# A change to a kernel

A Trainium2 kernel in raw Bass. Each change is traced through the code before it is run; then its result is given, and at the end why.

## The inputs

From the reference program:

~~~python
kernel_name = 'mk_flamingo_gated_d2_seqx_r4_0ba456'
~~~

The reference program's inputs, by name, type and shape:

~~~text
x: float32 [4, 512, 512]
ctx_512: float32 [4, 512, 128]
g_xattn: float32 [2]
g_ffn: float32 [2]
L0_xattn_Wq: float32 [128, 128]
L0_xattn_Wk: float32 [128, 128]
L0_xattn_gamma_raw: float32 []
L0_ffn_w_gate: float32 [2048, 512]
L0_ffn_w_up: float32 [2048, 512]
L0_ffn_w_down: float32 [512, 2048]
L1_xattn_Wc: float32 [512, 512]
L1_xattn_bc: float32 [512]
L1_ffn_gate_kernel: float32 [512, 8]
L1_ffn_w0_kernel: float32 [8, 512, 1024]
L1_ffn_w1_kernel: float32 [8, 512, 1024]
L1_ffn_wo_kernel: float32 [8, 1024, 512]
~~~

## The kernel

This version passes the check below. Parts that the changes do not touch are left out, as marked.

~~~python
from contextlib import ExitStack
import concourse.bass as bass
from concourse import mybir
P = 128
NB, S, D = 4, 512, 512
DC = 128
TPB = S // P
NT = NB * TPB
I = 2048
BLK = 32
TOPK = int(S * 0.3)
# ... lines 12 to 18 stand in the diff
CH = 1024
WSCALE = 64.0
# ... lines 21 to 26 left out
SIM_SCALE = 1.0 / (float(DC // 4) ** 0.5 * 4)
# ... lines 28 to 32 left out
F32, BF16, F16 = mybir.dt.float32, mybir.dt.bfloat16, mybir.dt.float16
F8, I32, U32 = mybir.dt.float8e4, mybir.dt.int32, mybir.dt.uint32
AX = mybir.AxisListType.X
def beyond(step, n):
    return not isinstance(step, int) or step > n
def bass_flamingo(nc, x, ctx_512, g_xattn, g_ffn, Wq, Wk, gamma_raw, w_gate, w_up, w_down,
                  Wc, bc, gate_kernel, w0, w1, wo, out):
    with ExitStack() as stack:
        def sb(name, shape, dt):
            return stack.enter_context(nc.sbuf_tensor(name, shape, dt))
        def sem(name):
            return stack.enter_context(nc.semaphore(name))
        PS = stack.enter_context(nc.psum_tensor("PS", [P, 8 * 512], F32))
        bank = [PS[:, i * 512:(i + 1) * 512] for i in range(8)]
        X = sb("X", [P, NT * D], F32)
# ... lines 48 to 50 left out
        ident_h = sb("ident_h", [P, P], F16)
        par = sb("par", [P, 8], F32)
        tg = sb("tg", [P, 8], F32)
        coef = sb("coef", [P, 4], F32)
        stats = sb("stats", [P, NT * 6], F32)
        lnt = sb("lnt", [P, 5, NT], F32)
        vare = sb("vare", [P, NT], F32)
# ... lines 58 to 65 stand in the diff
        id0 = sem("id0"); id_ready = sem("id_ready"); coef_ready = sem("coef_ready")
        ln_stats = sem("ln_stats"); ln_pow = sem("ln_pow"); ln_ready = sem("ln_ready")
# ... lines 68 to 70 left out
        wt_ps = sem("wt_ps"); wt_sb = sem("wt_sb")
        ht_ps = sem("ht_ps"); ht_sb = sem("ht_sb"); qk_ps = sem("qk_ps"); qk_sb = sem("qk_sb")
# ... lines 73 to 79 stand in the diff
        s1 = R3[:, 5632:5648]
        s2 = R3[:, 5648:5664]
# ... lines 82 to 156 left out
        rm_done = sem("rm_done")
        st_ps = sem("st_ps"); exp_done = sem("exp_done"); pv_ps = sem("pv_ps"); sx_done = sem("sx_done"); sx_step = sem("sx_step")
# ... lines 159 to 170 stand in the diff
        LG = R2[:, 2560:2688]
# ... lines 172 to 187 stand in the diff
        wraw_in = [sem(f"wraw_in{k}") for k in range(RING)]
        cut_hi = sem("cut_hi"); cut_lo = sem("cut_lo"); gk_in = sem("gk_in")
        dz_ready = sem("dz_ready"); dhi = sem("dhi"); dlo = sem("dlo"); dzt_ps = sem("dzt_ps")
        dzt_sb = sem("dzt_sb")
        lg_ps = sem("lg_ps"); lg_sb = sem("lg_sb"); rstep = sem("rstep"); gap = sem("gap")
        gap_exp = sem("gap_exp")
# ... lines 194 to 206 stand in the diff
                engine.sem_inc(s, 1)
        def sp_load(sp):
            sp.dma_start(C[:, :].rearrange("p (b t d) -> p b t d", b=NB, t=TPB),
# ... lines 210 to 212 left out
            sp.dma_start(par[:, 0:2], g_xattn.partition_broadcast(P)).then_inc(par_in, 16)
            sp.dma_start(par[:, 2:4], g_ffn.partition_broadcast(P)).then_inc(par_in, 16)
            sp.dma_start(par[:, 4:5], gamma_raw.partition_broadcast(P)).then_inc(par_in, 16)
# ... lines 216 to 218 left out
        def pool_consts(pool):
# ... lines 220 to 222 left out
            nc.gpsimd.affine_select(out=ident[:], in_=ident[:], compare_op=ALU.not_equal, fill=1.0, base=0,
                                    pattern=[[-1, P]], channel_multiplier=1).then_inc(id0, 1)
            pool.wait_ge(id0, 3)
            nc.gpsimd.tensor_copy(ident_b[:], ident[:]).then_inc(id_ready, 1)
            nc.gpsimd.tensor_copy(ident_h[:], ident[:]).then_inc(id_ready, 1)
        def dve_moments(v, t):
            nc.vector.bn_stats(stats[:, bass.ds(t * 6, 6)], X[:, bass.ds(t * D, D)]).then_inc(ln_stats, 1)
        def ln_tiles(part):
            return slice(NT - 1, NT) if part else slice(0, NT - 1)
        def dve_ln_var(v, n, part):
            half, c, at = stats[:, :].rearrange("p (t k) -> p k t", k=6), ln_tiles(part), (2 * n + part) * 6
# ... lines 234 to 253 left out
        def pe_a(pe):
# ... lines 255 to 259 left out
            def turn(b):
                if b > 1:
                    pe.wait_ge(ht_sb, b - 1)
                for t in range(TPB):
                    mm = nc.tensor.transpose(bank[b % 2][:, t * P:(t + 1) * P],
                                             C[:, (b * TPB + t) * DC:(b * TPB + t + 1) * DC], ident[:])
                mm.then_inc(ht_ps, 1)
# ... lines 267 to 305 left out
        def act_a(act):
# ... lines 307 to 321 left out
            def similarity(b):
                for tile in range(b * TPB, (b + 1) * TPB):
                    act.wait_ge(sim_ps, tile + 1)
                    nc.scalar.activation(SIM[:, tile * S:(tile + 1) * S], bank[4 + tile % TPB], ACT.Copy,
                                         scale=SIM_SCALE).then_inc(sim_sb, 1)
# ... lines 327 to 353 left out
        def pe_search(pe):
            pe.wait_ge(id_ready, 2)
            pe.wait_ge(sim_sb, NT)
            for h in range(HALVES + 2):
                def fold(tiles, weight):
                    lo, hi = tiles
# ... lines 360 to 690 left out
            def body(i, first=False, last=False):
                chain(i, 0, i * 18 + 12)
                v.wait_ge(ib_ready, i * 2 + 1)
                if not first:
                    finish(i - 1)
                chain(i, 1, i * 18 + 18)
                v.wait_ge(ib_ready, i * 2 + 2)
                if not last:
                    prep(i + 2, i * 18 + 24)
                    v.wait_ge(zb_ready, i + 3)
# ... lines 701 to 734 left out
            def turn(i, half):
                h = 2 * i + half
                pe.wait_ge(ib_ready, h + 1)
                if beyond(h, 0):
                    pe.wait_ge(it_sb, h)
                for c in range(8):
                    mm = nc.tensor.transpose(bank[4].bitcast(BF16)[:, c * P:(c + 1) * P],
                                             bib[:, c * P:(c + 1) * P], ident_b[:])
                mm.then_inc(it_ps, 1)
            def down(i, half):
                pe.wait_ge(it_sb, 2 * i + half + 1)
                if half == 0 and beyond(i, 0):
                    pe.wait_ge(x2_done, i)
                for c in range(8):
                    k = half * 8 + c
                    mm = nc.tensor.matmul(bank[5], bit2[:, c * P:(c + 1) * P], WDT[:, k * D:(k + 1) * D],
                                          start=(k == 0), stop=(k == 15))
                mm.then_inc(down_ps if half else down_half, 1)
# ... lines 753 to 785 left out
            def zcopy(i, b):
                act.wait_ge(zt_ps, i + 1)
                if beyond(i, 1):
                    act.wait_ge(gu_ps, 8 * i - 8)
                nc.scalar.copy(bzt[b], bank[6].bitcast(BF16)[:, 0:512]).then_inc(zt_sb, 1)
# ... lines 791 to 805 left out
            def body(i, b, last=False):
                if not last:
                    norm(i + 2)
                silu(i, 1)
                icopy(i, 0)
                zcopy(i + 1, 1 - b)
                silu(i + 1, 0)
                icopy(i, 1)
# ... lines 814 to 857 left out
            def low(i):
                v.wait_ge(qhi, i + 1)
                v.wait_ge(cz_ready, i + 1)
                nc.vector.tensor_tensor(twins(qs, 1), doubled(cz), twins(qs, 0), ALU.subtract).then_inc(qlo, 1)
# ... lines 862 to 957 left out
        def act_c(act):
            def high(i):
                act.wait_ge(qlo, i)
                act.wait_ge(qt_ps, i * 2)
                xt = X[:, i * D:(i + 1) * D]
                nc.scalar.activation(twins(qs, 0), doubled(xt), ACT.Identity, bias=nmr[:, i:i + 1],
                                     scale=rstd[:, i:i + 1]).then_inc(qhi, 1)
                nc.scalar.activation(cz, xt, ACT.Identity, bias=nmr[:, i:i + 1],
                                     scale=rstd[:, i:i + 1]).then_inc(cz_ready, 1)
# ... lines 967 to 1024 left out
        def pe_c(pe):
# ... lines 1026 to 1031 left out
            def scores(n):
# ... lines 1033 to 1036 left out
                at = i // TPB * 2048 + h // 4 * 512
# ... lines 1038 to 1042 left out
            def scores_t(k):
# ... lines 1044 to 1048 left out
                at = i // TPB * 2048 + g * 512 + c * P
# ... lines 1050 to 1052 left out
            def values(k):
# ... lines 1054 to 1057 left out
                at = (i // TPB * TPB + c) * DC + g * HD
# ... lines 1059 to 1104 left out
            for i in range(NT):
                for s in range(NH):
# ... lines 1107 to 1121 left out
                    if s == 4 and i:
                        if i + 2 < NT:
                            pe.wait_ge(qt_sb, 2 * i + 6)
                        elif i > 1:
                            pe.wait_ge(wc_used, i - 1)
# ... lines 1127 to 1145 left out
            pe.wait_ge(wc_used, NT - 1)
            sums(NT - 1)
            sums_turn(NT - 1)
            spread_turn(NT - 1)
# ... lines 1150 to 1169 stand in the diff
            pool.wait_ge(const_step, 2)
            nc.gpsimd.affine_select(out=upper[:], in_=upper[:], compare_op=ALU.is_gt, fill=0.0, base=0,
                                    pattern=[[1, P]], channel_multiplier=-1).then_inc(const_step, 1)
            nc.gpsimd.iota(iot[:, 0:128], pattern=[[0, NT], [1, NE]], base=0, channel_multiplier=0).then_inc(const_step, 1)
            pool.wait_ge(const_step, 4)
        def pool_route_tables(pool):
            pool.wait_ge(dhi, NT)
# ... lines 1177 to 1189 stand in the diff
            def prep(i, b):
                if beyond(i, 1):
                    v.wait_ge(dzt_ps, i - 1)
                    v.wait_ge(dlo, i - 1)
                    v.wait_ge(dhi, i - 1)
                nc.vector.tensor_scalar(dz[b], X[:, bass.ds(i * D, D)], rstd[:, bass.ds(i, 1)], nmr[:, bass.ds(i, 1)],
                                        ALU.mult, ALU.add).then_inc(dz_ready, 1)
# ... lines 1197 to 1203 stand in the diff
                nc.vector.tensor_copy(LG[:, bass.ds(i * NE, NE)], bank[2 + b][:, 0:NE]).then_inc(lg_sb, 1)
            prep(0, 0)
# ... lines 1206 to 1219 left out
            def after(ins):
                step[0] += 1
                ins.then_inc(rstep, 1)
                v.wait_ge(rstep, step[0])
            e_of, far_e, eq, pen, oh1, oh2, l2 = rt(0), rt(4), rt(5), rt(6), rt(7), rt(8), rt(9)
            m1, m2, i1 = rt(10, 16), rt(10)[:, 16:32], rt(10)[:, 32:48]
# ... lines 1226 to 1234 stand in the diff
                after(nc.vector.tensor_tensor(te(eq), te(src), over_e(m), ALU.is_equal))
                after(nc.vector.scalar_tensor_tensor(out=pen, in0=eq, scalar=-100.0, in1=far_e, op0=ALU.mult, op1=ALU.add))
                after(nc.vector.tensor_reduce(i1, te(pen), AX, ALU.min))
# ... lines 1238 to 1241 left out
            nc.vector.tensor_tensor(dgap, m2, m1, ALU.subtract).then_inc(gap, 1)
# ... lines 1243 to 1251 left out
            for k in (1, 2, 4, 8):
                after(nc.vector.tensor_copy(other[:, 0:k * NE], cur[:, 0:k * NE]))
# ... lines 1254 to 1263 stand in the diff
                after(nc.vector.tensor_tensor(o[:, k:NE], a[:, k:NE], a[:, 0:NE - k], ALU.add))
                a, o = o, (cs2 if o is cs else cs)
            after(nc.vector.tensor_tensor(pos, cur, tot, ALU.subtract))
# ... lines 1267 to 1270 left out
            for k, oh in enumerate((oh1, oh2)):
                after(nc.vector.tensor_tensor(pick, pos, oh, ALU.mult))
# ... lines 1273 to 1290 stand in the diff
                    act.wait_ge(lg_ps, i)
                nc.scalar.copy(dzt[b], bank[b]).then_inc(dzt_sb, 1)
# ... lines 1293 to 1301 left out
            nc.scalar.activation(rt(10)[:, 64:80], rt(10)[:, 48:64], ACT.Exp).then_inc(gap_exp, 1)
        def pe_route(pe):
            pe.wait_ge(gk_in, 16)
            def turn(i, b):
                pe.wait_ge(dz_ready, i + 1)
                if beyond(i, 1):
                    pe.wait_ge(dzt_sb, i - 1)
                for k in range(4):
                    mm = nc.tensor.transpose(bank[b][:, k * P:(k + 1) * P], dz[b][:, k * P:(k + 1) * P], ident[:])
                mm.then_inc(dzt_ps, 1)
            def logits(i, b):
# ... lines 1313 to 1318 left out
                mm.then_inc(lg_ps, 1)
# ... lines 1320 to 1328 left out
            nc.tensor.matmul(bank[2][:, 0:P], upper[:], rt(11), start=True, stop=True).then_inc(count_ps, 1)
            nc.tensor.matmul(bank[3][:, 0:P], ones[:], rt(11), start=True, stop=True).then_inc(count_ps, 1)
# ... lines 1331 to 1592 stand in the diff
            pool_linear(pool)
            pool_b_weights(pool)
            pool_ln(pool, 1)
            pool_ln(pool, 2)
            pool_sums(pool)
# ... lines 1598 to 1604 stand in the diff
            act_a(act)
# ... lines 1606 to 1621 left out
        def _(v):
            count_from_one(v, lg_sb)
            dve_a(v)
# ... lines 1625 to 1632 stand in the diff
def kernel(**inputs):
# ... lines 1634 to 1649 left out
~~~

## The check

Each version is built for the chip and then run in the instruction-level simulator with its race detector on. The run must end, and the outputs must be finite and agree with the reference within bounds. A version can fail by a data race, a semaphore race, a deadlock, NaN or inf, wrong values, a read of memory that it has not written, or a refusal by the build. The simulator fills memory that was never written with NaN and refuses most reads of bytes that still belong to an earlier tile. The race detector takes semaphore waits and drains, with what follows from them, as order. Queue order serves between TensorE's matmuls and transposes, except in the row-tile case below; on another engine it does not order a compute instruction's write after an earlier compute instruction's read, whatever the distance. It also counts as data races, when nothing orders them, two engines on one PSUM bank and 32-partition quadrant, reads included; two matmuls from different row tiles of one tiling mode into one bank and quadrant; and two Pool instructions in which different Q7 cores both read or both write the same 16 partitions, the cores being counted from each operand's start partition. A wait on an engine's compute instruction covers its earlier compute instructions. Most reads of SBUF or PSUM bytes last written under another tensor's name are refused, padding included.

## Change 1, to the kernel above

~~~diff
--- before.py
+++ after.py
@@ -12,7 +12,8 @@
 NH, HD = 16, 32
 NG = 4
 NE, MLP = 8, 1024
-SLOT = 256
+SLOT = 128
+ROW = 2 * D + 4
 NSLOT = (2 * NT * P - NE) // SLOT + NE
 RING = 6
 NCH = 12
@@ -58,8 +59,9 @@
         mhalf = sb("mhalf", [P, NT], F32)
         rstd = sb("rstd", [P, NT], F32)
         nmr = sb("nmr", [P, NT], F32)
-        R1 = sb("R1", [P, 16384], F32)
-        R2 = sb("R2", [P, 12288], F32)
+        R12 = sb("R12", [P, 28672], F32)
+        R1 = R12[:, 0:16384]
+        R2 = R12[:, 16384:28672]
         R3 = sb("R3", [P, 8192], F32)
         wring = sb("wring", [P, 4 * CH], F32)
         x_in = sem("x_in"); c_in = sem("c_in"); w_in = sem("w_in"); par_in = sem("par_in")
@@ -73,7 +75,6 @@
         sim_ps = sem("sim_ps"); sim_sb = sem("sim_sb"); sig_sb = sem("sig_sb")
         a_ready = sem("a_ready")
         at_ps = sem("at_ps"); x1_done = sem("x1_done"); lin = sem("lin")
-        stored = sem("stored")
         HT, QT, KT = ([R3[:, 1024 * k + 512 * n:1024 * k + 512 * n + 512] for n in range(2)] for k in range(3))
         WQK = R3[:, 5120:5376]
         WT = R3[:, 5376:5632]
@@ -159,12 +160,13 @@
         sum_ps = sem("sum_ps"); rs_done = sem("rs_done"); onorm = sem("onorm")
         wc_ps = sem("wc_ps"); wc_used = sem("wc_used"); cot_hi = sem("cot_hi"); cot_lo = sem("cot_lo")
         smo_sb = sem("smo_sb"); smt_ps = sem("smt_ps"); rsp_sb = sem("rsp_sb"); rst_ps = sem("rst_ps"); rcp_sb = sem("rcp_sb")
-        XS = nc.dram_tensor("slot_rows", [NSLOT * SLOT, 2 * D], F16)
-        YS = nc.dram_tensor("slot_out", [NSLOT * SLOT, D], F32)
-        zeros = R2[:, 8192:8192 + D].bitcast(F16)
+        XS = nc.dram_tensor("slot_rows", [NSLOT * SLOT, ROW], F16)
+        zeros = R2[:, 8192:8192 + ROW // 2]
+        rows_out = out.rearrange("b s d -> (b s) d")
         upper = sb("upper", [P, P], F32)
         ones = sb("ones", [P, P], F32)
-        ZHL = R1[:, 0:8192].bitcast(F16)
+        ZHL = R1[:, 0:NT * ROW // 2].bitcast(F16)
+        tags = R1[:, 0:NT * ROW // 2].rearrange("p (t n) -> p n t", t=NT)[:, D:D + 2]
         GK = R2[:, 0:32]
         dz = [R2[:, 512 + 512 * n:1024 + 512 * n] for n in range(2)]
         dzt = [R2[:, 1536 + 512 * n:2048 + 512 * n] for n in range(2)]
@@ -172,16 +174,25 @@
         rt = lambda n, w=128: R2[:, 3072 + 128 * n:3072 + 128 * n + w]
         wts = sb("wts", [P, 2, NT], F32)
         posi = sb("posi", [P, 2 * NT], I32)
-        slot_expert = sb("slot_expert", [P, 24], I32)
         iot = sb("iot", [P, 24 * 8], I32)
-        WSL = [R2[:, 0:12288].bitcast(F16), R1[:, 0:12288].bitcast(F16)]
-        ZT = [R1[:, 12288 + 1024 * n:13312 + 1024 * n].bitcast(F16) for n in range(2)]
-        zin = [R1[:, 14336 + 1024 * n:15360 + 1024 * n].bitcast(F16) for n in range(2)]
-        IH = R3[:, 0:1024].bitcast(F16)
-        IL = R3[:, 1024:2048].bitcast(F16)
-        SL = [R3[:, 2048 + 512 * n:2560 + 512 * n] for n in range(2)]
-        IT = [R3[:, 3072 + 512 * n:3584 + 512 * n] for n in range(2)]
-        ysb = [R3[:, 4096 + 1024 * n:5120 + 1024 * n] for n in range(2)]
+        WBIG = R12[:, :].bitcast(F16)
+        EVEN, ODD = 32768, 0
+        ZT = [R1[:, 12288 + 512 * n:12800 + 512 * n].bitcast(F16) for n in range(2)]
+        zin = [R1[:, 13312 + 516 * n:13312 + 516 * n + ROW // 2] for n in range(2)]
+        SIDX = R1[:, 14400:14440].bitcast(I32)
+        SWT = R1[:, 14440:14480]
+        slot_f = R1[:, 14520:14560]
+        slot_expert = R1[:, 14560:14600].bitcast(I32)
+        slot_place = R1[:, 14600:14640].bitcast(I32)
+        slots_upto = R1[:, 14640:14648].bitcast(I32)
+        turns = R1[:, 14648:14656]
+        SL = [R3[:, 512 * n:512 + 512 * n] for n in range(2)]
+        U = [R3[:, 1024 + 512 * n:1536 + 512 * n] for n in range(2)]
+        IT = [R3[:, 2048 + 512 * n:2560 + 512 * n] for n in range(2)]
+        IH = [R3[:, 3072 + 256 * n:3328 + 256 * n].bitcast(F16) for n in range(2)]
+        IL = [R3[:, 3584 + 256 * n:3840 + 256 * n].bitcast(F16) for n in range(2)]
+        ITT = [R3[:, 4096 + 512 * n:4608 + 512 * n].bitcast(F16) for n in range(2)]
+        ysb = [R3[:, 5120 + 512 * n:5632 + 512 * n] for n in range(2)]
         raw = ([wring[:, k * CH:(k + 1) * CH] for k in range(4)]
                + [R3[:, 6144 + k * CH:6144 + (k + 1) * CH] for k in range(2)])
         zero_set = sem("zero_set"); xs_zero = sem("xs_zero"); const_step = sem("const_step")
@@ -194,13 +205,11 @@
         count_ps = sem("count_ps"); placed = sem("placed"); routed = sem("routed")
         scattered = sem("scattered")
         zin_in = [sem(f"zin_in{n}") for n in range(2)]
-        slz_ps = sem("slz_ps"); slz_act = sem("slz_act"); slz_dve = sem("slz_dve"); h_ps = sem("h_ps")
-        sl_sb = sem("sl_sb"); it32 = sem("it32"); ih_sb = sem("ih_sb"); il_sb = sem("il_sb")
-        y_ps = sem("y_ps")
-        d_ps = sem("d_ps")
-        y_act = sem("y_act"); y_dve = sem("y_dve"); y_out = [sem(f"y_out{n}") for n in range(2)]
-        gathered = [sem(f"gathered{t}") for t in range(NT // 2)]
-        half_added = sem("half_added"); x4_done = sem("x4_done")
+        slz_ps = sem("slz_ps"); slz_act = sem("slz_act"); h_ps = sem("h_ps")
+        sl_sb = sem("sl_sb"); u_sb = sem("u_sb"); it32 = sem("it32"); ih_sb = sem("ih_sb"); il_sb = sem("il_sb")
+        it_turned = sem("it_turned"); itt_sb = sem("itt_sb"); d_ps = sem("d_ps")
+        tagged = sem("tagged"); y_sb = sem("y_sb")
+        x3_out = sem("x3_out"); added = sem("added")
         block = stack.enter_context(nc.Block())
         def count_from_one(engine, *sems):
             for s in sems:
@@ -1150,20 +1159,14 @@
             pe.wait_ge(rcp_sb, NT)
             project(NT - 1)
         def sp_zero(sp):
-            sp.wait_ge(zero_set, 1)
+            sp.wait_ge(zero_set, 2)
             sp.dma_start(XS[:, :].rearrange("(p r) n -> p r n", p=P),
-                         zeros.unsqueeze(1).broadcast_to([P, NSLOT * SLOT // P, 2 * D])).then_inc(xs_zero, 16)
-        def chunk_place(w, c):
-            at = (c % 4) * 6 * CH + (c // 4) * 2 * CH
-            return w[:, at:at + CH], w[:, at + CH:at + 2 * CH]
-        def act_cut(act, s, n, c):
-            act.wait_ge(wraw_in[c % RING], s * 32 + (c // RING) * 16 + 16)
-            nc.scalar.activation(chunk_place(WSL[n], c)[0], raw[c % RING], ACT.Copy, scale=WSCALE).then_inc(cut_hi, 1)
-        def dve_cut(v, s, n, c):
-            hi, lo = chunk_place(WSL[n], c)
-            v.wait_ge(cut_hi, s * NCH + c + 1)
-            nc.vector.scalar_tensor_tensor(out=lo, in0=raw[c % RING], scalar=WSCALE, in1=hi, op0=ALU.mult,
-                                           op1=ALU.subtract).then_inc(cut_lo, 1)
+                         zeros.bitcast(F16).unsqueeze(1).broadcast_to([P, NSLOT * SLOT // P, ROW])).then_inc(xs_zero, 16)
+        def chunk_place(e, c):
+            at = (ODD if e % 2 else EVEN) + (c % 4) * 6 * CH + (c // 4) * 2 * CH
+            return WBIG[:, at:at + CH], WBIG[:, at + CH:at + 2 * CH]
+        def chunk_landed(engine, e, c):
+            engine.wait_ge(wraw_in[c % RING], (e * NCH + c) // RING * 16 + 16)
         def pool_d_consts(pool):
             nc.gpsimd.memset(ones[:], 1.0).then_inc(const_step, 1)
             nc.gpsimd.memset(upper[:], 1.0).then_inc(const_step, 1)
@@ -1177,13 +1180,17 @@
             pool.wait_ge(lg_sb, 2)
             nc.gpsimd.tensor_copy(rt(0), iot[:, 0:128]).then_inc(const_step, 1)
             pool.wait_ge(const_step, 5)
-            nc.gpsimd.iota(iot[:, 0:64], pattern=[[0, NE], [SLOT, 8]], base=0, channel_multiplier=0).then_inc(const_step, 1)
+            nc.gpsimd.iota(iot[:, 0:128], pattern=[[0, NE], [SLOT, 16]], base=0, channel_multiplier=0).then_inc(const_step, 1)
             pool.wait_ge(const_step, 6)
-            nc.gpsimd.tensor_copy(rt(1, 64), iot[:, 0:64]).then_inc(const_step, 1)
-            pool.wait_ge(const_step, 7)
-            nc.gpsimd.iota(iot[:, 0:192], pattern=[[1, 24], [0, NE]], base=0, channel_multiplier=0).then_inc(const_step, 1)
+            nc.gpsimd.tensor_copy(rt(1), iot[:, 0:128]).then_inc(const_step, 1)
+            nc.gpsimd.iota(rt(29, 320).bitcast(I32), pattern=[[1, 40], [0, NE]], base=0, channel_multiplier=0).then_inc(const_step, 1)
             pool.wait_ge(const_step, 8)
-            nc.gpsimd.tensor_copy(rt(2, 192), iot[:, 0:192]).then_inc(const_step, 1)
+            nc.gpsimd.tensor_copy(rt(26, 320), rt(29, 320).bitcast(I32)).then_inc(const_step, 1)
+            nc.gpsimd.iota(iot[:, 128:144], pattern=[[P, NT]], base=0, channel_multiplier=1).then_inc(const_step, 1)
+            nc.gpsimd.memset(turns, 1.0).then_inc(const_step, 1)
+            pool.wait_ge(const_step, 11)
+            nc.gpsimd.memset(turns.rearrange("p (a b) -> p a b", b=2)[:, :, 1], -1.0).then_inc(const_step, 1)
+            nc.gpsimd.tensor_copy(tags[:, 0], iot[:, 128:144]).then_inc(const_step, 1)
         def dve_route(v):
             dve_ln_scale(v, 3)
             v.wait_ge(ln_ready, 4)
@@ -1197,7 +1204,7 @@
             def low(i, b):
                 v.wait_ge(dhi, i + 1)
                 v.wait_ge(dz_ready, i + 1)
-                nc.vector.tensor_tensor(ZHL[:, bass.ds(i * 1024 + 512, 512)], dz[b], ZHL[:, bass.ds(i * 1024, 512)],
+                nc.vector.tensor_tensor(ZHL[:, bass.ds(i * ROW + 512, 512)], dz[b], ZHL[:, bass.ds(i * ROW, 512)],
                                         ALU.subtract).then_inc(dlo, 1)
             def logits(i, b):
                 v.wait_ge(lg_ps, i + 2)
@@ -1226,9 +1233,9 @@
             dgap, egap, den = rt(10)[:, 48:64], rt(10)[:, 64:80], rt(10)[:, 80:96]
             both, pre, tot, inc, inc2 = rt(11), rt(12), rt(13), rt(14), rt(15)
             cmp, ns, cs, cs2, pos, pick, posf = rt(16), rt(18, 8), rt(18)[:, 8:16], rt(18)[:, 16:24], rt(19), rt(20), rt(21, 32)
-            cmp3, ef = rt(22, 192), rt(24, 24)
+            cmp3, par = rt(22, 320), rt(25, 40)
             v.wait_ge(lg_sb, NT + 1)
-            v.wait_ge(const_step, 9)
+            v.wait_ge(const_step, 13)
             after(nc.vector.tensor_scalar(far_e, e_of, 100.0, None, ALU.add))
             for src, m, oh in ((LG, m1, oh1), (l2, m2, oh2)):
                 after(nc.vector.tensor_reduce(m, te(src), AX, ALU.max))
@@ -1254,10 +1261,11 @@
                 after(nc.vector.tensor_tensor(other[:, k * NE:], cur[:, k * NE:], cur[:, 0:P - k * NE], ALU.add))
                 cur, other = other, (inc2 if other is inc else inc)
             total = cur[:, (NT - 1) * NE:]
-            c3 = cmp[:, 0:64].rearrange("p (e j) -> p e j", j=8)
-            after(nc.vector.tensor_tensor(c3, total.unsqueeze(2).broadcast_to([P, NE, 8]),
-                                          rt(1, 64).rearrange("p (e j) -> p e j", j=8), ALU.is_gt))
+            c3 = cmp.rearrange("p (e j) -> p e j", j=16)
+            after(nc.vector.tensor_tensor(c3, total.unsqueeze(2).broadcast_to([P, NE, 16]),
+                                          rt(1).rearrange("p (e j) -> p e j", j=16), ALU.is_gt))
             after(nc.vector.tensor_reduce(ns, c3, AX, ALU.add))
+            after(nc.vector.tensor_scalar(ns, ns, 1.0, None, ALU.max))
             a, o = ns, cs
             for k in (1, 2, 4):
                 after(nc.vector.tensor_copy(o[:, 0:k], a[:, 0:k]))
@@ -1273,18 +1281,22 @@
                 after(nc.vector.tensor_reduce(posf[:, k * NT:(k + 1) * NT], te(pick), AX, ALU.add))
             nc.vector.tensor_copy(posi[:], posf).then_inc(placed, 1)
             s3 = cmp3.rearrange("p (s e) -> p s e", e=NE)
-            after(nc.vector.tensor_tensor(s3, a.unsqueeze(1).broadcast_to([P, 24, NE]),
-                                          rt(2, 192).rearrange("p (s e) -> p s e", e=NE), ALU.is_le))
-            after(nc.vector.tensor_reduce(ef, s3, AX, ALU.add))
-            after(nc.vector.tensor_scalar(ef, ef, float(NE - 1), None, ALU.min))
-            nc.vector.tensor_copy(slot_expert[:], ef).then_inc(routed, 1)
+            after(nc.vector.tensor_tensor(s3, a.unsqueeze(1).broadcast_to([P, 40, NE]),
+                                          rt(26, 320).rearrange("p (s e) -> p s e", e=NE), ALU.is_le))
+            after(nc.vector.tensor_reduce(slot_f, s3[:, :, 0:NE - 1], AX, ALU.add))
+            after(nc.vector.tensor_tensor(s3, s3, turns.unsqueeze(1).broadcast_to([P, 40, NE]), ALU.mult))
+            after(nc.vector.tensor_reduce(par, s3[:, :, 0:NE - 1], AX, ALU.add))
+            after(nc.vector.tensor_scalar(par, par, float(ODD - EVEN), float(EVEN), ALU.mult, ALU.add))
+            after(nc.vector.tensor_copy(slot_place, par))
+            after(nc.vector.tensor_copy(slots_upto, a))
+            nc.vector.tensor_copy(slot_expert, slot_f).then_inc(routed, 1)
         def act_route(act):
             act.wait_ge(wct_ps, 4)
             act.dma_start(GK.rearrange("p (k e) -> p k e", e=NE),
                           gate_kernel.rearrange("(k p) e -> p k e", p=P)).then_inc(gk_in, 16)
             def high(i, b):
                 act.wait_ge(dz_ready, i + 1)
-                nc.scalar.copy(ZHL[:, bass.ds(i * 1024, 512)], dz[b]).then_inc(dhi, 1)
+                nc.scalar.copy(ZHL[:, bass.ds(i * ROW, 512)], dz[b]).then_inc(dhi, 1)
             def zcopy(i, b):
                 act.wait_ge(dzt_ps, i + 1)
                 if beyond(i, 1):
@@ -1331,262 +1343,264 @@
         def pool_scatter(pool):
             pool.wait_ge(placed, 1)
             pool.wait_ge(xs_zero, 16)
-            for t in range(NT):
-                for k in range(2):
+            for k in range(2):
+                if k:
+                    pool.wait_ge(scattered, NT * 16)
+                nc.gpsimd.tensor_copy(tags[:, 1], wts[:, k, :]).then_inc(tagged, 1)
+                pool.wait_ge(tagged, k + 1)
+                for t in range(NT):
                     c = k * NT + t
                     nc.gpsimd.indirect_dma_start(
                         out=XS[:, :], out_offset=bass.IndirectOffsetOnAxis(ap=posi[:, c:c + 1], axis=0),
-                        in_=ZHL[:, t * 1024:(t + 1) * 1024], in_offset=None).then_inc(scattered, 16)
-        def sp_slots(sp):
-            w0_c = w0.rearrange("e (k p) m -> (e k) p m", p=P)
-            w1_c = w1.rearrange("e (k p) m -> (e k) p m", p=P)
-            wo_c = wo.rearrange("e (k c p) m -> (e k) p c m", p=P, c=2)
-            def expert_of(s):
-                return sp.value_load(slot_expert[0:1, bass.ds(s, 1)], min_val=0, max_val=NE - 1)
-            def load(e, s, c):
-                if beyond(s, 0) or c >= RING:
-                    sp.wait_ge(cut_lo, s * NCH + c - RING + 1)
-                r = c % RING
-                if c < 8:
-                    sp.dma_start(raw[r], (w0_c if c < 4 else w1_c)[bass.ds(e * 4 + c % 4, 1)].rearrange(
-                        "a p m -> p (a m)")).then_inc(wraw_in[r], 16)
-                else:
-                    sp.dma_start(raw[r].rearrange("p (c m) -> p c m", c=2),
-                                 wo_c[bass.ds(e * 4 + c % 4, 1)].rearrange("a p c m -> p (a c) m")).then_inc(wraw_in[r], 16)
-            def rows(s, n):
-                sp.dma_start(zin[n].rearrange("p (t n) -> p t n", t=2),
-                             XS[bass.ds(s * SLOT, SLOT), :].rearrange("(t p) n -> p t n", p=P)).then_inc(zin_in[n], 16)
-            def store(s, n):
-                sp.wait_ge(y_act, s + 1)
-                sp.wait_ge(y_dve, s + 1)
-                sp.dma_start(YS[bass.ds(s * SLOT, SLOT), :].rearrange("(t p) n -> p t n", p=P),
-                             ysb[n].rearrange("p (t n) -> p t n", t=2)).then_inc(y_out[n], 16)
-            sp.wait_ge(routed, 1)
-            e = expert_of(0)
-            for c in range(NCH):
-                load(e, 0, c)
-            sp.wait_ge(scattered, 2 * NT * 16)
-            rows(0, 0)
-            rows(1, 1)
-            e = expert_of(1)
-            for c in range(NCH):
-                load(e, 1, c)
-            def turn(s, n):
-                e = expert_of(s)
-                for c in range(6):
-                    load(e, s, c)
-                store(s - 2, n)
-                sp.wait_ge(slz_ps, s - 1)
-                rows(s, n)
-                for c in range(6, NCH):
-                    load(e, s, c)
-            with sp.Fori(2, NSLOT - 1, 2) as s:
-                turn(s, 0)
-                turn(s + 1, 1)
-            turn(NSLOT - 1, 0)
-            store(NSLOT - 2, 1)
-            store(NSLOT - 1, 0)
+                        in_=ZHL[:, t * ROW:(t + 1) * ROW], in_offset=None).then_inc(scattered, 16)
+        def sp_x3(sp):
+            sp.wait_ge(wc_used, NT)
+            for b in range(NB):
+                sp.dma_start(out[b].rearrange("(t p) d -> p t d", p=P),
+                             X[:, b * TPB * D:(b + 1) * TPB * D].rearrange("p (t d) -> p t d", t=TPB)).then_inc(x3_out, 16)
+        def sp_experts(sp):
+            sp.wait_ge(lg_ps, 2)
+            for e in range(NE):
+                for c in range(NCH):
+                    n = e * NCH + c
+                    if n >= RING:
+                        sp.wait_ge(cut_lo, n - RING + 1)
+                    r = c % RING
+                    if c < 8:
+                        sp.dma_start(raw[r], (w0 if c < 4 else w1)[e, (c % 4) * P:(c % 4 + 1) * P, :]).then_inc(wraw_in[r], 16)
+                    else:
+                        sp.dma_start(raw[r].rearrange("p (c m) -> p c m", c=2),
+                                     wo[e, (c % 4) * 2 * P:(c % 4 + 1) * 2 * P, :].rearrange(
+                                         "(c p) m -> p c m", p=P)).then_inc(wraw_in[r], 16)
+        PARTS = ((0, 0), (0, 1), (1, 0))
         def pe_slots(pe):
+            def weights(place, at):
+                return WBIG[:, bass.ds(place + at, 512)]
             def zturn(s, n):
                 pe.wait_ge(zin_in[n], (s - n) * 8 + 16)
                 pe.wait_ge(slz_act, s)
-                pe.wait_ge(slz_dve, s)
-                for hl in range(2):
-                    for k in range(4):
-                        for t in range(2):
-                            at = t * 1024 + hl * 512 + k * P
-                            mm = nc.tensor.transpose(bank[4 + hl].bitcast(F16)[:, k * SLOT + t * P:k * SLOT + (t + 1) * P],
-                                                     zin[n][:, at:at + P], ident_h[:])
+                for c in range(8):
+                    mm = nc.tensor.transpose(bank[5].bitcast(F16)[:, c * P:(c + 1) * P],
+                                             zin[n].bitcast(F16)[:, c * P:(c + 1) * P], ident_h[:])
                 mm.then_inc(slz_ps, 1)
-            def hidden(s, n, j):
-                if j == 0:
-                    pe.wait_ge(cut_lo, s * NCH + 8)
-                    pe.wait_ge(slz_act, s + 1)
-                    pe.wait_ge(slz_dve, s + 1)
-                if beyond(s, 0) or j >= 2:
-                    pe.wait_ge(it32, s * 4 + j - 1)
-                w, z = WSL[n], ZT[n]
-                for m in range(2):
-                    c = 2 * j + m
-                    for g in range(2):
-                        for k in range(4):
-                            for pw, pz in ((0, 0), (0, 1), (1, 0)):
-                                at = k * 6 * CH + g * 2 * CH + pw * CH + c * P
-                                mm = nc.tensor.matmul(bank[2 * (j % 2) + m][:, g * SLOT:(g + 1) * SLOT], w[:, at:at + P],
-                                                      z[:, pz * 1024 + k * SLOT:pz * 1024 + (k + 1) * SLOT],
-                                                      start=(k == 0 and pw == 0 and pz == 0),
-                                                      stop=(k == 3 and pw == 1))
-                mm.then_inc(h_ps, 1)
-            def down(s, n, j):
-                pe.wait_ge(il_sb, s * 4 + j + 1)
-                pe.wait_ge(cut_lo, s * NCH + 8 + j + 1)
-                if j == 0:
-                    pe.wait_ge(y_act, s)
-                    pe.wait_ge(y_dve, s)
-                w = WSL[n]
-                for m in range(2):
-                    c = 2 * j + m
-                    for t in range(2):
-                        for src, pw in ((IH, 0), (IL, 0), (IH, 1)):
-                            at = (c // 2) * 6 * CH + 4 * CH + pw * CH + (c % 2) * D
-                            mm = nc.tensor.matmul(bank[6 + t], src[:, c * SLOT + t * P:c * SLOT + (t + 1) * P],
-                                                  w[:, at:at + D], start=(c == 0 and src is IH and pw == 0),
-                                                  stop=(c == 7 and pw == 1))
-                mm.then_inc(y_ps if j == 3 else d_ps, 1)
-            def body(s, n, last):
-                hidden(s, n, 1)
-                down(s, n, 0)
+            def hidden(s, n, half, place, steps):
+                for i in steps:
+                    g, k, (pw, pz) = i // 12, i % 12 // 3, PARTS[i % 3]
+                    if i % 12 == 0 and beyond(s, 0):
+                        pe.wait_ge(u_sb if g else sl_sb, s * 2 + half - 1)
+                    at = k * 6 * CH + g * 2 * CH + pw * CH + half * 512
+                    mm = nc.tensor.matmul(bank[2 * half + g], ZT[n][:, (4 * pz + k) * P:(4 * pz + k + 1) * P],
+                                          weights(place, at), start=(i % 12 == 0), stop=(i % 12 == 11))
+                    if i % 12 == 11:
+                        mm.then_inc(h_ps, 1)
+            def turn(s, half):
+                pe.wait_ge(il_sb, s * 2 + half + 1)
+                if beyond(s, 0):
+                    pe.wait_ge(itt_sb, s * 2 + half - 1)
+                for c in range(8):
+                    src = (IL if c // 4 else IH)[half]
+                    mm = nc.tensor.transpose(bank[6 + half].bitcast(F16)[:, c * P:(c + 1) * P],
+                                             src[:, c % 4 * P:(c % 4 + 1) * P], ident_h[:])
+                mm.then_inc(it_turned, 1)
+            def down(s, half, place):
+                pe.wait_ge(itt_sb, s * 2 + half + 1)
+                if half == 0 and beyond(s, 0):
+                    pe.wait_ge(y_sb, s)
+                for i in range(12):
+                    c, (pw, pz) = half * 4 + i // 3, PARTS[i % 3]
+                    at = (c // 2) * 6 * CH + 4 * CH + pw * CH + (c % 2) * D
+                    mm = nc.tensor.matmul(bank[4], ITT[half][:, (4 * pz + c % 4) * P:(4 * pz + c % 4 + 1) * P],
+                                          weights(place, at), start=(half == 0 and i == 0), stop=(half == 1 and i == 11))
+                mm.then_inc(d_ps, 1)
+            def slot(s, n, expert, place, before, last):
+                pe.wait_ge(slz_act, s + 1)
+                pe.wait_ge(cut_lo, expert * NCH + 8)
+                hidden(s, n, 0, place, range(0, 16))
+                if before is not None:
+                    turn(s - 1, 1)
+                hidden(s, n, 0, place, range(16, 24))
+                if before is not None:
+                    down(s - 1, 1, before)
+                hidden(s, n, 1, place, range(0, 16))
+                turn(s, 0)
+                hidden(s, n, 1, place, range(16, 24))
                 if not last:
                     zturn(s + 1, 1 - n)
-                hidden(s, n, 2)
-                down(s, n, 1)
-                hidden(s, n, 3)
-                down(s, n, 2)
-                if not last:
-                    hidden(s + 1, 1 - n, 0)
-                down(s, n, 3)
+                pe.wait_ge(cut_lo, expert * NCH + 12)
+                down(s, 0, place)
+            def expert_of(s):
+                return pe.value_load(slot_expert[0:1, bass.ds(s, 1)], min_val=0, max_val=NE - 1)
+            def place_of(s):
+                return pe.value_load(slot_place[0:1, bass.ds(s, 1)], min_val=0, max_val=EVEN)
             pe.wait_ge(routed, 1)
             zturn(0, 0)
-            hidden(0, 0, 0)
-            body(0, 0, False)
-            body(1, 1, False)
-            with pe.Fori(2, NSLOT - 1, 2) as s:
-                body(s, 0, False)
-                body(s + 1, 1, False)
-            body(NSLOT - 1, 0, True)
-        def two(ap):
-            return ap.rearrange("p (m c) -> p m c", m=2)
+            slot(0, 0, 0, EVEN, None, False)
+            before = EVEN
+            for s in (1, 2):
+                place = place_of(s)
+                slot(s, s % 2, expert_of(s), place, before, False)
+                before = place
+            with pe.Fori(3, NSLOT - 4, 2) as s:
+                before, place = place_of(s - 1), place_of(s)
+                slot(s, 1, expert_of(s), place, before, False)
+                after = place_of(s + 1)
+                slot(s + 1, 0, expert_of(s + 1), after, place, False)
+            before = place_of(NSLOT - 5)
+            for s in range(NSLOT - 4, NSLOT):
+                place = place_of(s)
+                slot(s, s % 2, expert_of(s), place, before, s == NSLOT - 1)
+                before = place
+            turn(NSLOT - 1, 1)
+            down(NSLOT - 1, 1, before)
         def act_slots(act):
-            def zcopy(s, n):
+            def first_cut(c):
+                chunk_landed(act, 0, c)
+                nc.scalar.activation(chunk_place(0, c)[0], raw[c % RING], ACT.Copy, scale=WSCALE).then_inc(cut_hi, 1)
+            def rows(s, n):
+                act.dma_start(zin[n].bitcast(F16), XS[bass.ds(s * SLOT, SLOT), :]).then_inc(zin_in[n], 16)
+            def zcopy(s, n, more):
                 act.wait_ge(slz_ps, s + 1)
                 if beyond(s, 1):
                     act.wait_ge(h_ps, s * 4 - 4)
-                nc.scalar.copy(ZT[n][:, 0:1024], bank[4].bitcast(F16)).then_inc(slz_act, 1)
-            def cuts(s, n, cs):
-                for c in cs:
-                    act_cut(act, s, n, c)
-            def pair(s, j, cut=None):
-                b, q = j % 2, s * 4 + j
-                act.wait_ge(h_ps, q + 1)
-                if beyond(q, 1):
-                    act.wait_ge(it32, q - 1)
-                nc.scalar.activation(two(SL[b]), two(PS[:, 1024 * b:1024 * b + 1024])[:, :, 0:SLOT], ACT.Silu,
-                                     scale=1.0 / WSCALE).then_inc(sl_sb, 1)
-                if cut:
-                    cuts(*cut, (3 * j,))
-                act.wait_ge(it32, q + 1)
-                act.wait_ge(y_ps, s)
-                nc.scalar.copy(IH[:, 512 * j:512 * j + 512], IT[b]).then_inc(ih_sb, 1)
-                if cut:
-                    cuts(*cut, (3 * j + 1, 3 * j + 2))
-            def out_copy(s, n):
-                act.wait_ge(y_ps, s + 1)
+                nc.scalar.copy(ZT[n], bank[5].bitcast(F16)).then_inc(slz_act, 1)
+                if more:
+                    act.wait_ge(tagged, s * 2 + 4)
+                    rows(s + 2, n)
+            def gate(s, half):
+                act.wait_ge(h_ps, s * 4 + 2 * half + 1)
+                if beyond(s, 0):
+                    act.wait_ge(it32, s * 2 + half - 1)
+                nc.scalar.activation(SL[half], bank[2 * half], ACT.Silu, scale=1.0 / WSCALE).then_inc(sl_sb, 1)
+            def up(s, half):
+                act.wait_ge(h_ps, s * 4 + 2 * half + 2)
+                nc.scalar.activation(U[half], bank[2 * half + 1], ACT.Copy, scale=1.0 / WSCALE).then_inc(u_sb, 1)
+            def high(s, half):
+                act.wait_ge(it32, s * 2 + half + 1)
+                if beyond(s, 0):
+                    act.wait_ge(it_turned, s * 2 + half - 1)
+                nc.scalar.copy(IH[half], IT[half]).then_inc(ih_sb, 1)
+            def turned(s, half):
+                act.wait_ge(it_turned, s * 2 + half + 1)
+                if beyond(s, 0):
+                    act.wait_ge(d_ps, s * 2 + half - 1)
+                nc.scalar.copy(ITT[half], bank[6 + half].bitcast(F16)).then_inc(itt_sb, 1)
+            def weigh(s, n):
+                act.wait_ge(d_ps, s * 2 + 2)
+                act.wait_ge(tagged, s * 2 + 4)
                 if beyond(s, 1):
-                    act.wait_ge(y_out[n], (s - n) * 8)
-                nc.scalar.copy(ysb[n][:, 0:512], bank[6]).then_inc(y_act, 1)
-            def body(s, n, left):
-                for j in range(1, 4):
-                    pair(s, j, (s + 1, 1 - n) if left else None)
-                    if left and j == 2:
-                        zcopy(s + 1, 1 - n)
-                out_copy(s, n)
-                if left:
-                    pair(s + 1, 0, (s + 2, n) if left > 1 else None)
-            cuts(0, 0, range(NCH))
-            zcopy(0, 0)
-            pair(0, 0, (1, 1))
-            body(0, 0, 3)
-            body(1, 1, 3)
-            with act.Fori(2, NSLOT - 3, 2) as s:
-                body(s, 0, 3)
-                body(s + 1, 1, 3)
-            body(NSLOT - 3, 0, 2)
-            body(NSLOT - 2, 1, 1)
-            body(NSLOT - 1, 0, 0)
-        def dve_slots(v):
-            def zcopy(s, n):
-                v.wait_ge(slz_ps, s + 1)
-                if beyond(s, 1):
-                    v.wait_ge(h_ps, s * 4 - 4)
-                nc.vector.tensor_copy(ZT[n][:, 1024:2048], bank[5].bitcast(F16)).then_inc(slz_dve, 1)
-            def pair(s, j, cut=None):
-                b, q = j % 2, s * 4 + j
-                v.wait_ge(sl_sb, q + 1)
-                if beyond(q, 1):
-                    v.wait_ge(ih_sb, q - 1)
-                    v.wait_ge(il_sb, q - 1)
-                nc.vector.scalar_tensor_tensor(out=two(IT[b]), in0=two(PS[:, 1024 * b:1024 * b + 1024])[:, :, SLOT:512],
-                                               scalar=1.0 / WSCALE, in1=two(SL[b]), op0=ALU.mult,
-                                               op1=ALU.mult).then_inc(it32, 1)
-                if cut:
-                    dve_cut(v, *cut, 3 * j)
-                v.wait_ge(ih_sb, q + 1)
-                v.wait_ge(it32, q + 1)
-                v.wait_ge(y_ps, s)
-                nc.vector.tensor_tensor(IL[:, 512 * j:512 * j + 512], IT[b], IH[:, 512 * j:512 * j + 512],
-                                        ALU.subtract).then_inc(il_sb, 1)
-                if cut:
-                    dve_cut(v, *cut, 3 * j + 1)
-                    dve_cut(v, *cut, 3 * j + 2)
-            def out_copy(s, n):
-                v.wait_ge(y_ps, s + 1)
-                if beyond(s, 1):
-                    v.wait_ge(y_out[n], (s - n) * 8)
-                nc.vector.tensor_copy(ysb[n][:, 512:1024], bank[7]).then_inc(y_dve, 1)
-            def body(s, n, left):
-                for j in range(1, 4):
-                    pair(s, j, (s + 1, 1 - n) if left else None)
-                    if left and j == 2:
-                        zcopy(s + 1, 1 - n)
-                out_copy(s, n)
-                if left:
-                    pair(s + 1, 0, (s + 2, n) if left > 1 else None)
+                    act.wait_ge(added, (s - 1) * 16)
+                nc.scalar.activation(ysb[n], bank[4], ACT.Copy, scale=SWT[:, bass.ds(s, 1)]).then_inc(y_sb, 1)
+            def slot(s, n, first, last, more):
+                gate(s, 0)
+                if not first:
+                    turned(s - 1, 1)
+                up(s, 0)
+                high(s, 0)
+                if not first:
+                    weigh(s - 1, 1 - n)
+                gate(s, 1)
+                turned(s, 0)
+                up(s, 1)
+                if not last:
+                    zcopy(s + 1, 1 - n, more)
+                high(s, 1)
+            act.wait_ge(routed, 1)
             for c in range(NCH):
-                dve_cut(v, 0, 0, c)
-            zcopy(0, 0)
-            pair(0, 0, (1, 1))
-            body(0, 0, 3)
-            body(1, 1, 3)
-            with v.Fori(2, NSLOT - 3, 2) as s:
-                body(s, 0, 3)
-                body(s + 1, 1, 3)
-            body(NSLOT - 3, 0, 2)
-            body(NSLOT - 2, 1, 1)
-            body(NSLOT - 1, 0, 0)
-        def pool_gather(pool):
-            pool.wait_ge(y_out[0], (NSLOT + 1) // 2 * 16)
-            pool.wait_ge(y_out[1], NSLOT // 2 * 16)
-            for t in range(NT):
-                for k in range(2):
-                    nc.gpsimd.indirect_dma_start(
-                        out=R1[:, (2 * t + k) * D:(2 * t + k + 1) * D], out_offset=None, in_=YS[:, :],
-                        in_offset=bass.IndirectOffsetOnAxis(ap=posi[:, k * NT + t:k * NT + t + 1], axis=0)
-                    ).then_inc(gathered[t // 2], 16)
-        def dve_combine(v):
-            for t in range(NT):
-                xt = X[:, t * D:(t + 1) * D]
-                v.wait_ge(gathered[t // 2], 64)
-                nc.vector.scalar_tensor_tensor(out=xt, in0=R1[:, 2 * t * D:(2 * t + 1) * D], scalar=wts[:, 0, t:t + 1],
-                                               in1=xt, op0=ALU.mult, op1=ALU.add).then_inc(half_added, 1)
-                v.wait_ge(half_added, t + 1)
-                nc.vector.scalar_tensor_tensor(out=xt, in0=R1[:, (2 * t + 1) * D:(2 * t + 2) * D],
-                                               scalar=wts[:, 1, t:t + 1], in1=xt, op0=ALU.mult,
-                                               op1=ALU.add).then_inc(x4_done, 1)
+                first_cut(c)
+            act.wait_ge(scattered, 2 * NT * 16)
+            rows(0, 0)
+            rows(1, 1)
+            zcopy(0, 0, True)
+            for s in range(3):
+                slot(s, s % 2, s == 0, False, True)
+            with act.Fori(3, NSLOT - 4, 2) as s:
+                slot(s, 1, False, False, True)
+                slot(s + 1, 0, False, False, True)
+            for s in range(NSLOT - 4, NSLOT):
+                slot(s, s % 2, False, s == NSLOT - 1, s + 3 < NSLOT)
+            turned(NSLOT - 1, 1)
+            weigh(NSLOT - 1, 0)
+        def dve_experts(v):
+            def high(e, c):
+                chunk_landed(v, e, c)
+                nc.vector.tensor_scalar(chunk_place(e, c)[0], raw[c % RING], WSCALE, None, ALU.mult).then_inc(cut_hi, 1)
+            def low(e, c):
+                hi, lo = chunk_place(e, c)
+                chunk_landed(v, e, c)
+                v.wait_ge(cut_hi, e * NCH + c + 1)
+                nc.vector.scalar_tensor_tensor(out=lo, in0=raw[c % RING], scalar=WSCALE, in1=hi, op0=ALU.mult,
+                                               op1=ALU.subtract).then_inc(cut_lo, 1)
+            for c in range(NCH):
+                low(0, c)
+            v.wait_ge(scattered, 2 * NT * 16)
+            for e in range(1, NE):
+                if e > 1:
+                    slots = v.value_load(slots_upto[0:1, e - 2:e - 1], min_val=1, max_val=NSLOT)
+                    v.wait_ge(d_ps, slots * 2)
+                high(e, 0)
+                for c in range(1, NCH):
+                    high(e, c)
+                    low(e, c - 1)
+                low(e, NCH - 1)
+        def pool_slots(pool):
+            def tag(s):
+                z = zin[s % 2]
+                pool.wait_ge(zin_in[s % 2], s // 2 * 16 + 16)
+                nc.gpsimd.tensor_copy(SIDX[:, s:s + 1], z[:, D:D + 1]).then_inc(tagged, 1)
+                nc.gpsimd.tensor_copy(SWT[:, s:s + 1], z[:, D + 1:D + 2]).then_inc(tagged, 1)
+            def product(s, half):
+                q = s * 2 + half
+                pool.wait_ge(sl_sb, q + 1)
+                pool.wait_ge(u_sb, q + 1)
+                if s:
+                    pool.wait_ge(ih_sb, q - 1)
+                    pool.wait_ge(il_sb, q - 1)
+                nc.gpsimd.tensor_tensor(IT[half], SL[half], U[half], ALU.mult).then_inc(it32, 1)
+            def low(s, half):
+                q = s * 2 + half
+                pool.wait_ge(ih_sb, q + 1)
+                pool.wait_ge(it32, q + 1)
+                if s:
+                    pool.wait_ge(it_turned, q - 1)
+                nc.gpsimd.tensor_tensor(IL[half], IT[half], IH[half], ALU.subtract).then_inc(il_sb, 1)
+            def add(s):
+                pool.wait_ge(y_sb, s + 1)
+                pool.wait_ge(tagged, s * 2 + 4)
+                if s:
+                    pool.wait_ge(added, s * 16)
+                else:
+                    pool.wait_ge(x3_out, NB * 16)
+                nc.gpsimd.indirect_dma_start(
+                    out=rows_out, out_offset=bass.IndirectOffsetOnAxis(ap=SIDX[:, s:s + 1], axis=0),
+                    in_=ysb[s % 2], in_offset=None, bounds_check=NT * P - 1, oob_is_err=False,
+                    compute_op=ALU.add).then_inc(added, 16)
+            pool.wait_ge(routed, 1)
+            tag(0)
+            for s in range(NSLOT):
+                product(s, 0)
+                low(s, 0)
+                if s:
+                    add(s - 1)
+                product(s, 1)
+                if s + 1 < NSLOT:
+                    tag(s + 1)
+                low(s, 1)
+            add(NSLOT - 1)
+            pool.wait_ge(added, NSLOT * 16)
         @block.sync
         def _(sp):
             sp_load(sp)
             sp_zero(sp)
             sp_weights(sp)
             sp_c(sp)
-            sp_slots(sp)
-            for b in range(NB):
-                sp.wait_ge(x4_done, (b + 1) * TPB)
-                sp.dma_start(out[b].rearrange("(t p) d -> p t d", p=P),
-                             X[:, b * TPB * D:(b + 1) * TPB * D].rearrange("p (t d) -> p t d", t=TPB)).then_inc(stored, 16)
-            sp.wait_ge(stored, NB * 16)
+            sp_x3(sp)
+            sp_experts(sp)
+            sp.wait_ge(x3_out, NB * 16)
+            sp.wait_ge(added, NSLOT * 16)
         @block.gpsimd
         def _(pool):
-            nc.gpsimd.memset(zeros, 0.0).then_inc(zero_set, 1)
+            nc.gpsimd.memset(zeros[:, 0:D], 0.0).then_inc(zero_set, 1)
+            nc.gpsimd.memset(zeros[:, D:ROW // 2], float(2 * NT * P)).then_inc(zero_set, 1)
             pool_consts(pool)
             pool_d_consts(pool)
             pool_ln(pool, 0)
@@ -1598,7 +1612,7 @@
             pool_ln(pool, 3)
             pool_route_tables(pool)
             pool_scatter(pool)
-            pool_gather(pool)
+            pool_slots(pool)
         @block.scalar
         def _(act):
             count_from_one(act, wtr_sb)
@@ -1625,8 +1639,7 @@
             dve_b(v)
             dve_c(v)
             dve_route(v)
-            dve_slots(v)
-            dve_combine(v)
+            dve_experts(v)
 _INS = ['x', 'ctx_512', 'g_xattn', 'g_ffn', 'L0_xattn_Wq', 'L0_xattn_Wk', 'L0_xattn_gamma_raw', 'L0_ffn_w_gate',
         'L0_ffn_w_up', 'L0_ffn_w_down', 'L1_xattn_Wc', 'L1_xattn_bc', 'L1_ffn_gate_kernel', 'L1_ffn_w0_kernel',
         'L1_ffn_w1_kernel', 'L1_ffn_wo_kernel']
~~~

### Trace

1. The hunks, in order.
- Constants: `SLOT` 256→128, `ROW` = 1028, NSLOT = 4088//128 + 8 = 39.
- `R1` and `R2` become slices of one tensor `R12` with 28672 columns. `stored` is dropped.
- `XS` gets 1028 columns, `YS` goes, `zeros` is 514 fp32 columns, and `ZHL` has a stride of 514 fp32 with two tag columns.
- New layout in R1/R3: `WBIG`, `ZT`, `zin`, `SIDX`, `SWT`, `slot_place`, `slots_upto`, `turns`, `SL`, `U`, `IT`, `IH`, `IL`, `ITT`, `ysb`.
- Semaphores `u_sb`, `it_turned`, `itt_sb`, `tagged`, `y_sb`, `x3_out`, `added` are new.
- Zero fill, route tables (`const_step` to 13), 16 thresholds, 40 slots, parity table.
- Scatter with tags. SP writes x3 and streams the experts once. PE, ACT and Pool run the slots, and DVE cuts weights. Pool accumulates into `out`.

2. Are 39 slots and 16 thresholds enough? One expert receives at most 2048 rows, and `total > 128j` for j = 0..15 counts up to 16. `max(ns, 1)` gives an empty expert one slot. With m empty experts the sum is at most 8 + (4088+m)//128 = 39 for m ≤ 7. The bound holds.

3. Do the spaces overlap? ODD covers R12 fp32 columns 0:12288, and EVEN starts at fp16 32768, which is R2's first column. The largest operand end is 32768 + 18432 + 4096 + 1024 + 512 + 512 = 57344, the exact width. `ZT` is 12288:13312, `zin` ends at 14342, and the small tables start at 14400. `ZHL` ends at 8224. In R2, `rt(22,320)` ends at 6208, `rt(25)` begins at 6272, `rt(26,320)` is 6400:6720, and `rt(29,320)` ends at 7104. In R3, `ysb` ends at 6144, where `raw[4]` begins. No live pair collides.

4. `zeros` grows from 512 to 514 columns, 8192:8706. Might an earlier phase own R2 column 8704? The phase layouts are in left-out lines, and so are the waits on `xs_zero` but Pool's in `pool_scatter`. Nothing printed shows a clash, so this stays a small residue.

5. `const_step`: ones 1, upper 2, select 3, iota 4, `rt(0)` 5, iota 6, `rt(1)` 7, iota into `rt(29)` 8, `rt(26)` 9, iota 10, `turns` 11, odd `turns` 12, `tags[:, 0]` 13. The waits for 2, 4, 5, 6, 8 and 11 cover each rewrite or read on Pool, and DVE waits for 13. Pool's `wait_ge(dhi, NT)` precedes the tag copy. DVE `low` writes columns i*1028+512 to i*1028+1023 and the tags lie at 1024:1028, so they are disjoint.

6. Parity: the sum over seven experts of (a_e ≤ s)·(±1) is 1 for an odd expert and 0 for an even one. `par*(0-32768)+32768` gives ODD or EVEN. `s3` is multiplied in place only after `slot_f` was reduced and `rstep` waited. `slot_expert` ends at 7 because the last column is dropped.

7. Scatter: `tagged` is 1, then 16 DMAs, a wait for 256, rewritten tags, `tagged` 2, 16 more. The rewrite cannot overtake the source reads. Wait `placed` covers DVE's earlier `wts`. Each row is 1028 fp16, index at fp32 column 512 and weight at 513; padding holds 4096.0 in both. The fp16 view of the tags can hold NaN bit patterns, but no compute instruction reads columns 1024:1028 as fp16: PE's transposes stop at 8·128, and Pool reads fp32. The DMAs that carry them are same-dtype copies.

8. The weight stream. SP waits `lg_ps` 2. `lg_ps` is evidently offset by one, as `low`'s neighbour waits `i + 2`, so 2 is the first logits. Those need `dzt_sb` from ACT and `dz_ready` from DVE, both after their phase C. Ring: chunk n waits `cut_lo` n-5, and chunk n-6 gives exactly that. `chunk_landed` for e=1, c=0 waits 12//6*16+16 = 48, the third load of ring 0. Correct. `cut_hi` comes from ACT for 1..12 and then DVE, which has waited for 12 in `low(0, 11)`.

9. Could DVE overwrite weights in use? Expert 1 waits `scattered` 512, which frees `ZHL`. Expert e > 1 waits `d_ps` ≥ 2·`slots_upto[e-2]`, the last `down` of expert e-2. That down is issued in slot a[e-2], which first waits on cuts of e-1 only. These depend on e-3, so no cycle arises. Expert 0's cuts into R2 wait for `routed`.

10. PE against ACT and Pool, slot s. `hidden` on bank 2·half waits `sl_sb` 2s+half-1, bank 2·half+1 the same on `u_sb`: gate/up of slot s-1. `turn` waits `il_sb` 2s+half+1 and `itt_sb` 2s+half-1. `down(s,0)` waits `y_sb` s, so bank 4 is read. Bank 5 is guarded by `slz_act` s. For `U`, `up` waits only `h_ps`, but ACT's earlier `gate(s, half)` waited `it32` 2s+half-1. `IH` is rewritten after `it_turned`, which followed `il_sb`, so Pool's read of it is done. `ITT` waits `d_ps` 2s+half-1. Each reuse is ordered.

11. Deadlock walk at s=1. PE: h_ps 5, then `turn(0,1)` needs `il_sb` 2, from Pool slot 0. ACT: `gate(1,0)`, `turned(0,1)`; PE h_ps 6 and `down(0,1)` gives `d_ps` 2. ACT `up(1,0)`; Pool product, `it32` 3; ACT `high`; `weigh(0)` sees `d_ps` 2 and `tagged` 4. Pool `low(1,0)`, then `add(0)` with `y_sb` 1. PE h_ps 7, `turn(1,0)` on `il_sb` 3, h_ps 8, `zturn(2)`. ACT `zcopy(2)` wants `tagged` 8, from Pool's `tag(2)` after `product(1,1)`, whose `u_sb` 4 ACT issued before. It closes.

12. Loop ends. `Fori(3, 35, 2)` runs 3..34, and 35..38 are unrolled with matching parity on PE and ACT. `rows(s+3)` ends with row block 38 at s=35. `zin_in[0]` for s=38 wants 38·8+16 = 320, and twenty even slots give 320. `rows(s+2, n)` is issued after `slz_ps` and `tagged`, so both readers of the semaphore have passed.

13. Output. SP stores X after `wc_used` 16, and the printed PE tail waits `wc_used` NT-1 before its last projection, so 16 fits the last tile; the increment itself is left out. Pool waits `x3_out` 64 before the first add and `added` 16s before each next one. The Trainium skill's DMA page says an accumulating DMA must wait for the earlier one and that indices within one must be unique. A slot holds one expert, so its tokens differ, and padding 4096 exceeds the bound 2047. Accumulation is issued from Pool, as that page requires.

14. Scale and operands. `ysb` is bank 4 times `SWT` without 1/64; the removed combine also used `wts` on unscaled `bank[6]`, so `wts` carries the factor. Pool's `product` and `low` touch only SBUF: `SL`, `U`, `IT`, `IH`, `IL`. `ysb[n]` is rewritten after `added` (s-1)·16, the end of add s-2. Register use on PE for `place + at` cannot be judged from the text.

15. No fault was found. The riskiest access is DVE's rewrite of a weight half while PE runs, closed by `v.wait_ge(d_ps, slots * 2)`. What remains is the two extra `zeros` columns and the builder's view of dynamic PE operands. The forecast is a pass.

Verdict before the run: it passes the check (chance of passing: 71 in 100).

### Result

The version produced NaN or inf.

~~~text
NonfiniteError: R12 has 3 nan elements, 0.002279912451361868%
~~~

## Trying a fix

The message counts 3 NaN elements of `R12`. 3 over 0.0000228 is 131584, which is 128 rows of `ROW` = 1028 elements, so the access takes a whole row as fp16. The first such read is the scatter's `in_=ZHL[:, t * ROW:(t + 1) * ROW]`. Its last two fp16 elements are the halves of the fp32 weight that `tensor_copy(tags[:, 1], wts[:, k, :])` wrote. A weight's low half is arbitrary mantissa bits, about one in 32 of which have an all-ones fp16 exponent, near four in 128. Step 7 named these patterns but excused the copies. A repair has to move whole rows under a dtype in which every word is finite. Fp32 serves: a finite fp16 in the upper half never fills the fp32 exponent. `rows` into `zin` has the same slip.

~~~diff
--- before.py
+++ after.py
@@ -161,5 +161,5 @@
         wc_ps = sem("wc_ps"); wc_used = sem("wc_used"); cot_hi = sem("cot_hi"); cot_lo = sem("cot_lo")
         smo_sb = sem("smo_sb"); smt_ps = sem("smt_ps"); rsp_sb = sem("rsp_sb"); rst_ps = sem("rst_ps"); rcp_sb = sem("rcp_sb")
-        XS = nc.dram_tensor("slot_rows", [NSLOT * SLOT, ROW], F16)
+        XS = nc.dram_tensor("slot_rows", [NSLOT * SLOT, ROW // 2], F32)
         zeros = R2[:, 8192:8192 + ROW // 2]
         rows_out = out.rearrange("b s d -> (b s) d")
@@ -1162,5 +1162,5 @@
             sp.wait_ge(zero_set, 2)
             sp.dma_start(XS[:, :].rearrange("(p r) n -> p r n", p=P),
-                         zeros.bitcast(F16).unsqueeze(1).broadcast_to([P, NSLOT * SLOT // P, ROW])).then_inc(xs_zero, 16)
+                         zeros.unsqueeze(1).broadcast_to([P, NSLOT * SLOT // P, ROW // 2])).then_inc(xs_zero, 16)
         def chunk_place(e, c):
             at = (ODD if e % 2 else EVEN) + (c % 4) * 6 * CH + (c // 4) * 2 * CH
@@ -1353,5 +1353,5 @@
                     nc.gpsimd.indirect_dma_start(
                         out=XS[:, :], out_offset=bass.IndirectOffsetOnAxis(ap=posi[:, c:c + 1], axis=0),
-                        in_=ZHL[:, t * ROW:(t + 1) * ROW], in_offset=None).then_inc(scattered, 16)
+                        in_=R1[:, t * (ROW // 2):(t + 1) * (ROW // 2)], in_offset=None).then_inc(scattered, 16)
         def sp_x3(sp):
             sp.wait_ge(wc_used, NT)
@@ -1458,5 +1458,5 @@
                 nc.scalar.activation(chunk_place(0, c)[0], raw[c % RING], ACT.Copy, scale=WSCALE).then_inc(cut_hi, 1)
             def rows(s, n):
-                act.dma_start(zin[n].bitcast(F16), XS[bass.ds(s * SLOT, SLOT), :]).then_inc(zin_in[n], 16)
+                act.dma_start(zin[n], XS[bass.ds(s * SLOT, SLOT), :]).then_inc(zin_in[n], 16)
             def zcopy(s, n, more):
                 act.wait_ge(slz_ps, s + 1)
~~~

All three kinds of copy now carry the same 2056 bytes per row as 514 fp32 words. Tags and padding are real fp32 values, and a word made of two finite fp16 values is finite, so no read shows NaN. PE still reads only columns 0:1024 as fp16. Offsets, semaphore counts and space are unchanged. The remaining risk is a second fault in the slot phase, which the first run likely never reached: an order missed by the trace, or the accumulate's bounds. Chance of passing: 76 in 100.

The patched version passed the check.

The run confirms that the fp32 view of whole rows removes the message, and the check found no second fault behind it; the patched version was not run on a chip. The patch only quiets the check: the same bytes reach the same places as before it. The copies move the same bytes in the same order, so the patch gives up nothing. The four hunks were not tested apart. "has to move whole rows" is too strict: moving the weights in a separate fp32 DMA should also do (not run).

## Why change 1 failed

The rule is the check's own: a version fails on "NaN or inf", and the run shows that a DMA's operand is judged in the dtype of the view through which it is read. Before the change the rows of `ZHL` held only `high` and `low` parts written as F16, with no fp32 tags. By the Trainium skill's DMA page a cast happens when the dtypes differ and the default operation is memcpy, so this fault would not hurt a chip (not run).

On a chip. Only the checker objects to this; by the code and the pages no harm to the result on a chip follows (not run).

The trace in hindsight. Step 7 reached the place and closed it wrongly: "The fp16 view of the tags can hold NaN bit patterns, but no compute instruction reads columns 1024:1028 as fp16". That sentence is true; the error is to rest the case on it, as if only compute operands were tested for finite values. The stated check fails a version on "NaN or inf" and makes no exception for DMA, and the scatter's operand is read as F16 through `ZHL = R1[:, 0:NT * ROW // 2].bitcast(F16)`.

Step 15 then dropped the point: it ranked the rewrite of weights behind `v.wait_ge(d_ps, slots * 2)` as the riskiest access and listed only the `zeros` columns and dynamic PE operands as residue. The NaN patterns named in step 7 belonged at the head of that list. The patched version leaves the rewrite of weights, the `zeros` columns and the PE operands as they were, and it passes. The counts in steps 2, 3, 8 and 12 hold when redone.

To carry over. When a change packs fp32 values into a row that a DMA moves under a 16-bit float view, work out which halves can have an all-ones exponent; this simulator tests a DMA's operand in the dtype of the view through which it is read, even where the copy only moves bytes.
